# A change to a kernel

A Trainium2 kernel in raw Bass. Each change is traced through the code before it is run; then its result is given, and at the end why.

## The inputs

From the reference program:

~~~python
kernel_name = 'mk_gnn_ffn_d2_gnn_r16_ba2c1b'
~~~

The reference program's inputs, by name, type and shape:

~~~text
x: float32 [3125, 512]
src: int32 [50000]
dst: int32 [50000]
L0_gnn_Ws: float32 [8, 512, 64]
L0_gnn_Wb: float32 [8, 64]
L0_gnn_a_w: float32 [8, 128]
L0_gnn_a_b: float32 [8]
L0_ffn_Wr: float32 [512, 8]
L0_ffn_W1: float32 [8, 512, 128]
L0_ffn_b1: float32 [8, 128]
L0_ffn_W2: float32 [8, 128, 512]
L0_ffn_b2: float32 [8, 512]
L1_gnn_W_l: float32 [512, 512]
L1_gnn_W_r: float32 [512, 512]
L1_gnn_b: float32 [512]
L1_ffn_gate_w: float32 [64, 512]
L1_ffn_w1: float32 [64, 512, 256]
L1_ffn_w3: float32 [64, 512, 256]
L1_ffn_w2: float32 [64, 256, 512]
L1_ffn_sw1: float32 [512, 512]
L1_ffn_sw3: float32 [512, 512]
L1_ffn_sw2: float32 [512, 512]
~~~

## The kernel

This version passes the check below. Parts that the changes do not touch are left out, as marked.

~~~python
from contextlib import ExitStack
import numpy as np
import concourse.bass as bass
from concourse import mybir
ALU = mybir.AluOpType
ACT = mybir.ActivationFunctionType
AX = mybir.AxisListType
F32 = mybir.dt.float32
BF16 = mybir.dt.bfloat16
I32 = mybir.dt.int32
U32 = mybir.dt.uint32
ds = bass.ds
P = 128
N = 3125
D = 512
KT = D // P
NT = -(-N // P)
# ... lines 18 to 20 left out
H0 = 8
HD = D // H0
SUP = 2
NSUP = -(-E // (P * SUP))
# ... lines 25 to 27 left out
NIT = NSUP + NX
HC = HD + 1
RW = H0 * HC + 2
NI2 = NIT // 2
BIG = 1.0e30
# ... lines 33 to 35 left out
E1, F1, TOP, CAP1 = 64, 256, 2, 1024
# ... lines 37 to 66 left out
def wait(eng, sem, value):
    if not isinstance(value, int) or value > 0:
        eng.wait_ge(sem, value)
# ... lines 70 to 72 left out
    def __init__(self, eng, sem, base=0):
        self.eng, self.sem, self.base, self.n = eng, sem, base, 0
# ... lines 75 to 86 left out
    def sb(self, name, shape, dt=F32):
        return self.ctx.enter_context(self.nc.sbuf_tensor(f"{self.name}_{name}", shape, dt))
    def ps(self, name, shape, dt=F32):
        return self.ctx.enter_context(self.nc.psum_tensor(f"{self.name}_{name}", shape, dt))
    def sem(self, name):
        s = self.ctx.enter_context(self.nc.semaphore(f"{self.name}_{name}"))
        self.sems.append(s.num)
        return s
# ... lines 95 to 131 left out
        ch, vv = Chain(v, self.stat, n * 2), self.nc.vector
# ... lines 133 to 137 left out
        ch, vv = Chain(v, self.inv, n), self.nc.vector
# ... lines 139 to 146 left out
def build(nc, a, out):
# ... lines 148 to 161 left out
    with ExitStack() as top:
        sb = lambda name, shape, dt=F32: top.enter_context(nc.sbuf_tensor(name, shape, dt))
        K = Shared()
        K.ident = sb("ident", [P, P])
        K.iota = sb("iota", [P, P])
        K.ones = sb("ones", [P, P])
        K.part = sb("part", [P, 1])
        K.src = sb("src_of_item", [P, NIT * SUP], I32)
        K.rel = sb("rel_of_item", [P, NIT * SUP])
        K.blk = sb("blk_of_item", [1, NIT], I32)
        K.rdeg = sb("rdeg", [P, NT, 1])
        K.a3 = sb("a3", [P, NT, 3, H0], BF16)
        with nc.sbuf_tensor("acc", [P, NT, RW], F32) as acc:
            phase_first(nc, K, a, tab0, esrc, edst, reld, pend, pqd, acc)
            phase_gat(nc, K, tab0, reld, pend, pqd, acc)
            with nc.sbuf_tensor("logits0", [P, NT, E0], F32) as lg:
# ... lines 178 to 187 left out
        with nc.sbuf_tensor("own", [P, NT, D], F32) as own:
            with nc.sbuf_tensor("acc1", [P, NT, D], F32) as acc:
                phase_aggregate(nc, K, "g1", tab2, acc, a, own)
# ... lines 191 to 198 stand in the diff
    FX = 6
    HB = H0 // 2 * HC
    WHOLE = (NSUP - 1) * SUP * P
    assert 2 * NI2 == NIT and NI2 <= P
    with Phase(nc, "fi") as p:
# ... lines 204 to 211 left out
        xT = p.sb("xT", [P, 2, D])
        row = p.sb("row", [P, RB, RW])
        score = p.sb("score", [P, NT, H0])
        res = p.sb("res", [P, NT, H0])
# ... lines 216 to 225 left out
        nb = p.sb("nb", [NI2, 2])
        dup = p.sb("dup", [NI2, 2, 2])
        di = p.sb("di", [NI2, 2, ND, SUP * P], I32)
        df = p.sb("df", [NI2, 2, ND, SUP * P])
        relf = p.sb("relf", [NI2, 2, SUP * P])
        relb = p.sb("relb", [NI2, 2, SUP * P], BF16)
        pp = p.sb("pp", [NI2, 2, SUP, 4, P])
        psT = [p.ps(f"psT{u}", [P, D]) for u in range(2)]
        psS = [p.ps(f"psS{u}", [P, 2, D]) for u in range(2)]
        psX = p.ps("psX", [P, D])
        psY = p.ps("psY", [P, D])
        psL, psK = psX[0:NI2, 0:NSUP], psX[0:1, 256:256 + NIT]
# ... lines 238 to 243 stand in the diff
        lastb = p.sem("lastb")
        spread = p.sem("spread")
        levels = p.sem("levels")
        counted = p.sem("counted")
        blocks = p.sem("blocks")
        ech = p.sem("ech")
        got = p.gather_sem("got")
        reldone = p.sem("reldone")
        pens = p.sem("pens")
        pst = p.sem("pst")
        rst = p.sem("rst")
        cleared = p.sem("cleared")
        itemt = p.sem("itemt")
        blkread = p.sem("blkread")
        wch = p.sem("wch")
        wready = p.sem("wready")
        xl = [p.sem(f"xl{q}") for q in range(FX)]
        normed = p.sem("normed")
        turned = p.sem("turned")
        copied = p.sem("copied")
        projected = p.sem("projected")
        kept = p.sem("kept")
# ... lines 266 to 269 left out
        def _(g):
# ... lines 271 to 275 left out
            for j in range(3):
                nc.gpsimd.iota(ip[:, j, :], [[NI2, 2]], base=j - 1, channel_multiplier=1,
                               allow_small_or_imprecise_dtypes=True).then_inc(firsts, 1)
            nc.gpsimd.memset(K.ident[:], 0.0).then_inc(idz, 1)
            nc.gpsimd.iota(K.iota[:], [[1, P]], base=0, channel_multiplier=0,
                           allow_small_or_imprecise_dtypes=True).then_inc(consts, 1)
            nc.gpsimd.iota(K.part[:], [[0, 1]], base=0, channel_multiplier=1,
                           allow_small_or_imprecise_dtypes=True).then_inc(consts, 1)
            g.wait_ge(idz, 1)
            nc.gpsimd.affine_select(out=K.ident[:], in_=K.ident[:], compare_op=ALU.not_equal, fill=1.0,
                                    base=0, pattern=[[-1, P]], channel_multiplier=1).then_inc(consts, 1)
            g.wait_ge(counted, 1)
            for q in range(2):
# ... lines 289 to 304 stand in the diff
                m = n - 4
# ... lines 306 to 316 stand in the diff
                            for j, k, e in ((0, 1, P - 1), (1, 3, 0)):
                                s.dma_start(pqd[j, q * NI2 * SUP:(q + 1) * NI2 * SUP].rearrange("(p h) -> p h", h=SUP),
                                            pp[:, q, :, k, e]).then_inc(pst, 16)
# ... lines 320 to 324 left out
        def _(c):
# ... lines 326 to 328 left out
            for t, lo, src in ((edst[0], 1, 0), (edst[2], 0, 1)):
                c.dma_start(rows(flat(t)[lo:lo + WHOLE]), rows(a["dst"][src:src + WHOLE])).then_inc(edge, 16)
# ... lines 331 to 333 left out
            for t, lo, hi, v in ((esrc, E, ESLOT, 0), (edst[1], E, ESLOT, 1), (edst[0], 0, 1, 2), (edst[0], E + 1, ESLOT, 1),
                                 (edst[2], E - 1, ESLOT - 1, 1), (edst[2], ESLOT - 1, ESLOT, 2)):
                c.dma_start(flat(t)[lo:hi].unsqueeze(0), pad[:, v, 0:hi - lo]).then_inc(edge, 16)
# ... lines 337 to 343 left out
            for n in range(NT + 2):
# ... lines 345 to 347 left out
                if 0 <= m < NT:
                    c.wait_ge(ln.ready, m + 1)
                    wait(c, turned, m - 1)
# ... lines 351 to 353 left out
                if 0 <= m < NT:
# ... lines 355 to 357 left out
                    c.wait_ge(turned, m + 1)
                    wait(c, projected, m - 1)
                    nc.scalar.activation(xT[:, m % 2, :], psT[m % 2][:], ACT.Copy).then_inc(copied, 1)
        @b.tensor
        def _(t):
            tens = nc.tensor
            id2 = K.ident[0:NI2, 0:NI2]
            t.wait_ge(consts, 4)
            for n in range(NT + 1):
                if n < NT:
                    t.wait_ge(normed, n + 1)
                    wait(t, copied, n - 1)
                    for kt in range(KT):
# ... lines 371 to 379 stand in the diff
                    wait(t, kept, m - 1)
                    for kt in range(KT):
                        lhs = xT[:, m % 2, kt * P:(kt + 1) * P]
                        tens.matmul(psS[m % 2][:, 0, 0:HB], lhs, w[:, kt, 0:HB], start=(kt == 0), stop=(kt == KT - 1))
# ... lines 384 to 395 stand in the diff
                        for h in range(SUP):
                            cols = slice((q * SUP + h) * NI2, (q * SUP + h + 1) * NI2)
                            tens.transpose(psX[:, cols], df[:, q, 0, h * P:(h + 1) * P], id2)
                            ins = tens.transpose(psY[:, cols], relf[:, q, h * P:(h + 1) * P], id2)
                    ins.then_inc(itemt, 1)
        @b.vector
        def _(v):
            vv = nc.vector
            nc.vector.memset(K.ones[:], 1.0).then_inc(consts, 1)
# ... lines 405 to 408 left out
            def scores_of(kt):
                src = (w[:, kt, 0:H0 * HC].rearrange("p (h c) -> p h c", c=HC) if kt < KT else wb[:])[:, :, 0:HD]
                wc(vv.tensor_tensor(prod[:, kt % 2], src.unsqueeze(1).to_broadcast([P, 2, H0, HD]), halves, ALU.mult))
                own = w[:, kt, 0:H0 * HC].rearrange("p (h c) -> p h c", c=HC)[:, :, HD:HC] if kt < KT else wb[:, :, HD:HC]
# ... lines 413 to 429 stand in the diff
                        ch(vv.tensor_scalar(junk[:], psL, ip[:, j, q:q + 1], 0.0, ALU.is_lt, ALU.add,
                                            accum_out=cnt[:, j, q:q + 1]))
                vv.tensor_copy(cnti[:], cnt[:, 1]).then_inc(counted, 1)
                vv.tensor_tensor(bcol[:], ip[:, 1], cnt[:, 1], ALU.subtract).then_inc(counted, 1)
                v.wait_ge(counted, 2)
# ... lines 435 to 471 stand in the diff
                    ps_of = lambda t: t[:, q * SUP * NI2:(q + 1) * SUP * NI2].rearrange("p (h i) -> p i h", h=SUP)
# ... lines 473 to 481 stand in the diff
                m = n - 1
                if 0 <= m < NT:
                    ln.finish(v, m, m % 2, normed)
                m = n - 3
                if 0 <= m < NT:
                    v.wait_ge(projected, m + 1)
                    wait(v, st[m % RB], 16 * (m // RB))
# ... lines 489 to 504 stand in the diff
OR = 4
HA = 4
def phase_gat(nc, K, tab0, reld, pend, pqd, acc):
    NG = len(GI)
    TG = max(GI) * SUP
    HV = H0 - HA
    HW = RW // 2
    LEAD = max(GI) + 4
# ... lines 513 to 518 stand in the diff
            r = (GS[g] * SUP + j) % RING
            k = min(tiles(g) - j, RING - r)
# ... lines 521 to 523 left out
    with Phase(nc, "g0") as p:
        LV = 2 * H0 * TG + 2
        G = p.sb("G", [P, RING, RW])
        oh = p.sb("oh", [P, OR, SUP, P])
        ot = p.sb("ot", [P, 2, TG * P], BF16)
        pen = p.sb("pen", [P, 2, 4, P])
# ... lines 530 to 532 left out
        pqr = p.sb("pqr", [1, 2, NIT * SUP])
        z = p.sb("z", [P, TG, H0])
# ... lines 535 to 548 stand in the diff
        psP = [p.ps(f"psP{u}", [P, D]) for u in range(2)]
        psZ = psM[:, 0:P]
        psI = psM[:, P:P + 2]
        psC = psM[:, P + 8:3 * P + 10]
        psF = psD[:, 3 * P + 8:3 * P + 8 + H0]
# ... lines 554 to 564 left out
        fch = p.sem("fch")
        fb = p.sem("fb")
# ... lines 567 to 573 stand in the diff
        mch = p.sem("mch")
        dd = p.sem("dd")
# ... lines 576 to 578 left out
        ft = p.sem("ft")
        scl = p.sem("scl")
# ... lines 581 to 591 left out
        def _(s):
            s.dma_start(pqr[:], pqd.rearrange("d t -> (d t)").unsqueeze(0).rearrange("o (d t) -> o d t", d=2)).then_inc(rl, 16)
            for g in range(NG):
                u, T, t0 = g % 2, tiles(g), GS[g] * SUP
                wait(s, td, g - 1)
                s.dma_start(ot[:, u, 0:T * P], reld.rearrange("i e -> (i e)")[t0 * P:(t0 + T) * P]
                            .partition_broadcast(P)).then_inc(ol[u], 16)
                wait(s, dd, g - 1)
                for h in range(H0):
                    s.dma_start(pen[h * T:(h + 1) * T, u], pend[t0:t0 + T]).then_inc(pl[u], 16)
                s.wait_ge(start, 1)
                s.dma_start(heads(pq[:, vb(g), fwd(T)])[:, :, 1:T],
                            pqd[0:1, t0:t0 + T - 1].unsqueeze(1).to_broadcast([1, H0, T - 1])).then_inc(pl[u], 16)
                s.dma_start(heads(pq[:, vb(g), bwd(T)])[:, :, 0:T - 1],
                            pqd[1:2, t0 + 1:t0 + T].unsqueeze(1).to_broadcast([1, H0, T - 1])).then_inc(pl[u], 16)
# ... lines 607 to 614 left out
        def _(t):
            tens = nc.tensor
            def targets(g, i):
# ... lines 618 to 621 left out
                blk = t.value_load(K.blk[0:1, i:i + 1], min_val=0, max_val=NT - 1)
# ... lines 623 to 628 left out
            def turn_scores(g):
# ... lines 630 to 633 left out
                tens.transpose(psZ[0:n, :], zz[:, 0:n], K.ident[:]).then_inc(zt, 1)
            def turn_ends(g):
                n = H0 * tiles(g)
                t.wait_ge(fb, g + 1)
                tens.transpose(psC[0:1, 0:n], F[0:n, P - 1:P], K.ident[0:n, 0:n])
                tens.transpose(psC[0:1, P:P + n], B[0:n, 0:1], K.ident[0:n, 0:n]).then_inc(ct, 1)
            def turn_carries(g):
                T = tiles(g)
# ... lines 642 to 644 left out
                tens.transpose(psI[0:n, 0:1], C[:, fwd(T)], K.ident[0:1, 0:1])
                tens.transpose(psI[0:n, 1:2], C[:, bwd(T)], K.ident[0:1, 0:1]).then_inc(ci, 1)
            def turn_weights(g):
# ... lines 648 to 663 stand in the diff
                    for h in range(SUP):
                        ins = tens.matmul(psA[u][:, f, 0:HW], oh[:, n % OR, h, :], G[:, r + h, f * HW:(f + 1) * HW],
# ... lines 666 to 668 left out
            for i in range(GS[0], GS[1]):
# ... lines 670 to 673 left out
            turn_weights(0)
            for i in range(GS[1], GS[2]):
# ... lines 676 to 688 stand in the diff
                    k = n - max(GS[g] - LEAD, GS[g - 1] - 4)
                    if 0 <= k < GI[g] // 2:
                        targets(g, GS[g] + 2 * k)
                        targets(g, GS[g] + 2 * k + 1)
        @b.scalar
        def _(c):
            sc = nc.scalar
            def weights(g):
                T = tiles(g)
                n = H0 * T
                if g:
                    c.wait_ge(dmd, g)
                    wait(c, ft, g - 1)
                    sc.activation(fx[:], dm[:], ACT.Exp).then_inc(fxd, 1)
# ... lines 703 to 708 stand in the diff
                                        psP[g % 2][:, 0:n].rearrange("p (h t) -> p t h", h=H0)[:, o:o + k, :], ACT.Copy)
                ins.then_inc(pc, 1)
            def scale(n):
                for h in range(SUP):
                    r = (n * SUP + h) % RING
                    for hd in range(HV, H0):
                        x = G[:, r, hd * HC:hd * HC + HD]
# ... lines 716 to 725 stand in the diff
        @b.vector
        def _(v):
            vv = nc.vector
            kz, kf, kc, km = Chain(v, zch), Chain(v, fch), Chain(v, cch), Chain(v, mch)
            vv.memset(V[:], -BIG)
            vv.memset(neg[:], -1.0)
            vv.memset(pq[:], -BIG).then_inc(start, 1)
            v.wait_ge(start, 1)
            def scores(g):
                T = tiles(g)
                n = H0 * T
                v.wait_ge(td, g + 1)
                wait(v, ft, g - 1)
# ... lines 739 to 741 left out
                v.wait_ge(gs[g % 3], 16 * sum(tiles(j) for j in range(g % 3, g + 1, 3)))
# ... lines 743 to 750 left out
            def scans(g):
# ... lines 752 to 755 left out
                vv.tensor_tensor_scan(B[0:n, ::-1], pen[0:n, u, 2, ::-1], F[0:n, ::-1], -BIG, ALU.add, ALU.max).then_inc(fb, 1)
            def carries(g):
                T, w_, t0 = tiles(g), vb(g), GS[g] * SUP
# ... lines 759 to 764 left out
                vv.tensor_tensor_scan(C[:, fwd(T)], pq[:, w_, fwd(T)], V[:, w_, fwd(T)], -BIG, ALU.add, ALU.max)
                vv.tensor_tensor_scan(C[:, bwd(T)][:, ::-1], pq[:, w_, bwd(T)][:, ::-1], V[:, w_, bwd(T)][:, ::-1],
                                      -BIG, ALU.add, ALU.max).then_inc(cr, 1)
# ... lines 768 to 770 left out
                if g:
                    came = heads(V[:, w_, fwd(T)])[:, :, 0]
                    kc(vv.scalar_tensor_tensor(mn[:], heads(C[:, bwd(T)])[:, :, 0], pqr[:, 1, t0:t0 + 1], firsts[:, :, 0],
                                               ALU.add, ALU.max))
# ... lines 775 to 792 stand in the diff
                r = n * SUP % RING
                wait(v, summed, n - OR + 1)
                vv.tensor_tensor(oh[:, n % OR], K.iota[:].unsqueeze(1).to_broadcast([P, SUP, P]),
                                 K.rel[:, n * SUP:(n + 1) * SUP].unsqueeze(2).to_broadcast([P, SUP, P]), ALU.is_equal)
                if n in GS:
                    v.wait_ge(pc, GS.index(n) + 1)
                g = next(g for g in range(NG) if GS[g] <= n < GS[g + 1])
                j = (n - GS[g]) * SUP
                w = psP[g % 2][:, 0:H0 * tiles(g)].rearrange("p (h t) -> p t h", h=H0)[:, j:j + SUP, 0:HV]
                x = G[:, r:r + SUP, 0:HV * HC].rearrange("p t (h c) -> p t h c", c=HC)[:, :, :, 0:HD]
                vv.tensor_tensor(x, x, w.unsqueeze(3).to_broadcast([P, SUP, HV, HD]), ALU.mult).then_inc(ready, 1)
            def add(n):
                u = n % 2
                blk = v.value_load(K.blk[0:1, n:n + 1], min_val=0, max_val=NT - 1)
                wait(v, added, n)
                if n and n in GS:
# ... lines 809 to 812 left out
                    v.wait_ge(ft, g)
                    vv.tensor_tensor(x, x, psF.unsqueeze(2).to_broadcast([P, H0, HC]), ALU.mult).then_inc(scl, 1)
                    v.wait_ge(scl, g)
                v.wait_ge(summed, n + 1)
                a1 = acc[:, ds(blk, 1), :].rearrange("p o (f c) -> p (o f) c", f=2)
                vv.tensor_tensor(a1, a1, psA[u][:, :, 0:HW], ALU.add).then_inc(added, 1)
            def turned_onehots(g):
                u, n = g % 2, tiles(g) * P
                v.wait_ge(ol[u], 16 * (g // 2) + 16)
                vv.tensor_scalar(ot[:, u, 0:n], ot[:, u, 0:n], K.part[:], None, ALU.is_equal).then_inc(od, 1)
# ... lines 823 to 825 left out
            turned_onehots(1)
            carries(0)
# ... lines 828 to 840 stand in the diff
                for g in range(2, NG):
                    if n == max(GS[g] - LEAD, GS[g - 1] - 4):
# ... lines 843 to 846 left out
GQ = 10
OB = 5
def phase_aggregate(nc, K, name, table, acc, a, own):
    with Phase(nc, name) as p:
        G = p.sb("G", [P, GQ, SUP, D])
        oh = p.sb("oh", [P, OB, SUP, P])
        psA = [p.ps(f"psA{u}", [P, D]) for u in range(2)]
        got = [p.gather_sem(f"got{q}") for q in range(GQ)]
# ... lines 855 to 864 left out
        wl = p.sem("wl")
        xl = [p.sem(f"xl{u}") for u in range(2)]
        turned = p.sem("turned")
        copied = p.sem("copied")
        prod = p.sem("prod")
        kept = p.sem("kept")
# ... lines 871 to 895 left out
        def _(g):
            for n in range(NIT):
                q = n % GQ
                wait(g, summed, n - GQ + 1)
                for h in range(SUP):
                    j = n * SUP + h
                    g.indirect_dma_start(G[:, q, h, :], None, table,
                                         bass.IndirectOffsetOnAxis(K.src[:, j:j + 1], 0)).then_inc(got[q], 16)
        @b.sync
        def _(s):
            s.dma_start(wr[:], a["L1_gnn_W_r"].rearrange("(k p) d -> p k d", p=P)).then_inc(wl, 16)
            s.dma_start(bb[:], a["L1_gnn_b"].partition_broadcast(P)).then_inc(wl, 16)
            def turn(k):
                for i, tile, half, u in owns(k):
                    wait(s, turned, i - 1)
# ... lines 911 to 915 left out
        def _(c):
            def turn(k):
                for i, tile, half, u in owns(k):
                    c.wait_ge(turned, i + 1)
                    wait(c, prod, i - 1)
                    nc.scalar.activation(xrT[:, u, :], psU[u][:], ACT.Copy).then_inc(copied, 1)
# ... lines 922 to 925 left out
        def _(t):
            def item(n, k, q):
                u = q % 2
                t.wait_ge(ready, n + 1)
                t.wait_ge(got[q], k * 32 + 32)
# ... lines 931 to 934 left out
            def between(k, q):
                for i, tile, half, u in owns(k):
                    if q == (5, 1)[u]:
# ... lines 938 to 942 left out
                        ins.then_inc(turned, 1)
                    if q == (7, 3)[u]:
                        t.wait_ge(copied, i + 1)
                        wait(t, kept, i - 1)
# ... lines 947 to 950 left out
            t.wait_ge(wl, 32)
            quads(t, item, ((OWN_TURNS, None),), between)
        @b.vector
        def _(v):
            vv = nc.vector
            vv.memset(acc[:], 0.0).then_inc(zero, 1)
# ... lines 957 to 962 left out
            def add(n, k, q):
                u = q % 2
                blk = v.value_load(K.blk[0:1, ds(n, 1)], min_val=0, max_val=NT - 1)
# ... lines 966 to 990 left out
def phase_attend(nc, K, a, acc, xmid, tab1, lg):
    with Phase(nc, "at") as p:
# ... lines 993 to 1001 left out
        wl = p.sem("wl")
# ... lines 1003 to 1005 left out
        turned = p.sem("turned")
# ... lines 1007 to 1015 left out
        def _(s):
            s.dma_start(wr[:], a["L0_ffn_Wr"].rearrange("(kt p) e -> p kt e", p=P)).then_inc(wl, 16)
            def step(n, k, q):
# ... lines 1019 to 1021 left out
                m, km, qm = back(n, k, q, 3, XB)
# ... lines 1023 to 1029 left out
        def _(c):
            def step(n, k, q):
# ... lines 1032 to 1034 left out
                m, km, qm = back(n, k, q, 1, XB)
                um = qm % 2
# ... lines 1037 to 1053 left out
        def _(t):
            t.wait_ge(wl, 16)
            def step(n, k, q):
# ... lines 1057 to 1063 left out
                m, um = n - 1, 1 - u
# ... lines 1065 to 1073 left out
        def _(v):
# ... lines 1075 to 1081 left out
            def step(n, k, q):
# ... lines 1083 to 1099 left out
                m, um = n - 4, u
# ... lines 1101 to 1110 left out
        sb = lambda name, shape, dt=F32: self.ctx.enter_context(self.nc.sbuf_tensor(f"ew_{name}", shape, dt))
# ... lines 1112 to 1128 left out
def phase_route0(nc, K, lg, tab1, sid, a, ew):
# ... lines 1130 to 1133 left out
    S = 16
    with Phase(nc, "r0") as p:
# ... lines 1136 to 1146 left out
        up = p.sb("up", [P, E0], I32)
# ... lines 1148 to 1307 left out
def phase_experts0(nc, K, a, tab1, sid, xmid, ew):
# ... lines 1309 to 1312 left out
    with Phase(nc, "e0") as p:
# ... lines 1314 to 1316 left out
        xT = p.sb("xT", [P, 2, KT, CAP0])
# ... lines 1318 to 1323 left out
        hd = p.sem("hd"); act = p.sem("act"); yd = p.sem("yd"); yb = p.sem("yb"); yr = p.sem("yr"); sca = p.gather_sem("sca")
# ... lines 1325 to 1438 left out
def phase_sage(nc, K, a, acc, own, xmid, tab3, ys, s13, s2, top, tix):
    XB = 4
# ... lines 1441 to 1453 left out
    with Phase(nc, "sg") as p:
# ... lines 1455 to 1460 left out
        xT = p.sb("xT", [P, 2, KT, P])
        h = p.sb("h", [P, 2, D])
        sg = p.sb("sg", [P, 2, D])
# ... lines 1464 to 1473 left out
        wl = p.sem("wl")
# ... lines 1475 to 1483 left out
        turned = p.sem("turned")
        cop = p.sem("cop")
        prod = p.sem("prod")
        hs = p.sem("hs")
        sgd = p.sem("sgd")
# ... lines 1489 to 1658 left out
NW = 4
FT = F1 // P
def phase_moe(nc, K, a, xmid, tab3, xsh, ys, xnT, s13, s2, top, tix, out):
# ... lines 1662 to 1665 left out
    XB = 4
# ... lines 1667 to 1670 left out
    with Phase(nc, "mo") as p:
# ... lines 1672 to 1683 left out
        eX, eH, eU, eY = psA, psB, psY, psR
        with ExitStack() as r1:
            rb = lambda name, shape, dt=F32: r1.enter_context(nc.sbuf_tensor(f"mo_{name}", shape, dt))
# ... lines 1687 to 1689 left out
            oh = rb("oh", [P, TOP, NT, E1], BF16)
# ... lines 1691 to 1720 left out
        xT = p.sb("xT", [P, 2, KT, P])
        sg = p.sb("sg", [P, 2, F1])
        hh = p.sb("hh", [P, 2, F1])
# ... lines 1724 to 1750 left out
        got = [p.gather_sem(f"got{q}") for q in range(NW)]
        wl = [p.sem(f"wl{q}") for q in range(NW)]
        vl = [p.sem(f"vl{q}") for q in range(NW)]
        st = [p.sem(f"st{q}") for q in range(NW)]
        turned = p.sem("turned")
        cop = p.sem("cop")
        up = p.sem("up")
        sgd = p.sem("sgd")
        hd = p.sem("hd")
        ht = p.sem("ht")
        hc = p.sem("hc")
# ... lines 1762 to 1772 left out
        def prev(n, k, q, j):
            return n - j, k + (q - j) // NW, (q - j) % NW
        def n_ok(n, q, j):
            if ended[0]:
                return q < j
            return not isinstance(n, int) or n >= j
# ... lines 1779 to 1792 left out
        def up_load(s, n, k, q, e):
            wait(s, up, n - NW + 1)
            for j, nm in enumerate(("L1_ffn_w1", "L1_ffn_w3")):
                s.dma_start(w13[:, q, :, j * F1:(j + 1) * F1],
                            a[nm][ds(e, 1)].rearrange("o (k p) f -> p (o k) f", p=P)).then_inc(wl[q], 16)
# ... lines 1798 to 1836 left out
        def _(q_):
# ... lines 1838 to 1841 left out
            def gather(n):
                wait(q_, turned, n - NW + 1)
                q_.indirect_dma_start(g[:, n % NW, :], None, tab3,
                                      bass.IndirectOffsetOnAxis(slot[:, n:n + 1], 0)).then_inc(got[n % NW], 16)
# ... lines 1846 to 1860 left out
        def shared_up(t, j, f):
            tiles = groups[j]
# ... lines 1863 to 1880 left out
        def _(t):
# ... lines 1882 to 1890 left out
            def overs():
                t.wait_ge(oqd, 1)
                tens.matmul(psR[1][0:1, 0:P], oq[:], K.ident[:], start=True, stop=True).then_inc(ovd, 1)
# ... lines 1894 to 1899 left out
            def turn():
                t.wait_ge(idd, 1)
                tens.transpose(psR[1][:, 0:NI1], idf[:], K.ident[0:NI1, 0:NI1]).then_inc(idt, 1)
# ... lines 1903 to 1910 left out
            shared_down(t, G1 - 1)
            t.wait_ge(routed, 1)
# ... lines 1913 to 1918 stand in the diff
                    t.wait_ge(cop, m + 1)
                    t.wait_ge(wl[qm], km * 32 + 32)
                    wait(t, hd, m - 1)
                    for kt in range(KT):
                        ins = tens.matmul(eH[um][:], xT[:, um, kt, :], w13[:, qm, kt, :],
                                          start=(kt == 0), stop=(kt == KT - 1))
# ... lines 1925 to 1942 stand in the diff
                    wait(t, yc, m - 1)
                    for c in range(FT):
                        ins = tens.matmul(eY[um][:], hT[:, um, c, :], w2[:, qm, c, :], start=(c == 0), stop=(c == FT - 1))
# ... lines 1946 to 1954 left out
        def _(c_):
            def shared_act(c):
                w_ = len(groups[c // KT]) * P
                c_.wait_ge(ab, c + 1)
                wait(c_, shd, c - 1)
                nc.scalar.activation(ssg[:, c % 2, 0:w_], psA[c % 2][:, 0:w_], ACT.Sigmoid).then_inc(ssd, 1)
            for c in range(G1 * KT):
# ... lines 1962 to 1972 stand in the diff
                    c_.wait_ge(ht, m + 1)
# ... lines 1974 to 1984 stand in the diff
                    c_.dma_start(ys[ds(m * P, P), :], y[:, qm, :]).then_inc(st[qm], 16)
            nt = run(c_, 3, step)
            shared_act(G1 * KT)
            for q in range(NW):
                c_.wait_ge(st[q], nt * 16 + 16)
            nc.scalar.activation(fin[:], K.part[0:1, :], ACT.Copy).then_inc(allst, 1)
# ... lines 1991 to 1993 left out
        def _(v):
# ... lines 1995 to 2022 left out
            vv.tensor_tensor(both[:], oh[:, 0], oh[:, 1], ALU.add).then_inc(bothd, 1)
# ... lines 2024 to 2093 left out
            lo = qf[:, 1].rearrange("p t k -> p (t k)")
# ... lines 2095 to 2126 left out
            def step(n, k, q):
                m, km, qm = prev(n, k, q, 1)
                um = qm % 2
# ... lines 2130 to 2135 left out
                m, km, qm = prev(n, k, q, 2)
                um = qm % 2
# ... lines 2138 to 2188 left out
~~~

## The check

Each version is built for the chip and then run in the instruction-level simulator with its race detector on. The run must end, and the outputs must be finite and agree with the reference within bounds. A version can fail by a data race, a semaphore race, a deadlock, NaN or inf, wrong values, a read of memory that it has not written, or a refusal by the build. The simulator fills memory that was never written with NaN and refuses most reads of bytes that still belong to an earlier tile.

## Change 1, to the kernel above

~~~diff
--- before.py
+++ after.py
@@ -191,8 +191,10 @@
                 phase_sage(nc, K, a, acc, own, xmid, tab3, ys, s13, s2, best, tix)
             phase_moe(nc, K, a, xmid, tab3, xsh, ys, own, s13, s2, best, tix, out)
 XB = 4
-EDGE_AT = 5
+EDGE_AT = 6
 READY_AT = 3
+CL = 2
+LATE = 2
 def phase_first(nc, K, a, tab0, esrc, edst, reld, pend, pqd, acc):
     ND = 4
     RB = 3
@@ -238,6 +240,8 @@
         consts = p.sem("consts")
         idz = p.sem("idz")
         wl = p.sem("wl")
+        wk = [p.sem(f"wk{kt}") for kt in range(KT)]
+        awl = p.sem("awl")
         padr = p.sem("padr")
         edge = p.sem("edge")
         firsts = p.sem("firsts")
@@ -289,16 +293,14 @@
                 for j, t in enumerate((esrc, edst[0], edst[1], edst[2])):
                     g.indirect_dma_start(di[:, q, j, :], None, t,
                                          bass.IndirectOffsetOnAxis(cnti[:, q:q + 1], 0)).then_inc(got, 16)
-            nc.gpsimd.memset(acc[:], 0.0).then_inc(cleared, 1)
-            g.wait_ge(cleared, 1)
             g.wait_ge(got, 2 * ND * 16)
         @b.sync
         def _(s):
             s.dma_start(aw[:].rearrange("p h d -> p (h d)"),
-                        a["L0_gnn_a_w"].rearrange("h d -> (h d)").partition_broadcast(P)).then_inc(wl, 16)
+                        a["L0_gnn_a_w"].rearrange("h d -> (h d)").partition_broadcast(P)).then_inc(awl, 16)
             for kt in range(KT):
                 s.dma_start(w[:, kt, 0:H0 * HC].rearrange("p (h c) -> p h c", c=HC)[:, :, 0:HD],
-                            a["L0_gnn_Ws"][:, kt * P:(kt + 1) * P, :].rearrange("h p d -> p h d")).then_inc(wl, 16)
+                            a["L0_gnn_Ws"][:, kt * P:(kt + 1) * P, :].rearrange("h p d -> p h d")).then_inc(wk[kt], 16)
             s.dma_start(wb[:, :, 0:HD], a["L0_gnn_Wb"].partition_broadcast(P)).then_inc(wl, 16)
             s.dma_start(ab[:], a["L0_gnn_a_b"].partition_broadcast(P)).then_inc(wl, 16)
             for n in range(NT + 4):
@@ -306,11 +308,12 @@
                 if 0 <= m < NT:
                     s.wait_ge(kept, m + 1)
                     s.dma_start(tab0[m * P:(m + 1) * P, :], row[:, m % RB, :]).then_inc(st[m % RB], 16)
-                if n == EDGE_AT + 1:
+                if n == EDGE_AT + 6:
                     s.wait_ge(reldone, 1)
                     s.dma_start(reld.rearrange("(q p) e -> p q e", q=2), relb[:]).then_inc(rst, 16)
-                    s.wait_ge(pens, 1)
-                    for q in range(2):
+                for q in range(2):
+                    if n == EDGE_AT + 9 + 2 * q:
+                        s.wait_ge(pens, q + 1)
                         s.dma_start(pend[q * NI2 * SUP:(q + 1) * NI2 * SUP].rearrange("(p h) j e -> p (h j e)", h=SUP),
                                     pp[:, q].rearrange("p h j e -> p (h j e)")).then_inc(pst, 16)
                         with nc.allow_non_contiguous_dma(reason="one word per tile"):
@@ -371,9 +374,10 @@
                         ins = tens.transpose(psT[n % 2][:, kt * P:(kt + 1) * P], xn[:, n % 2, kt * P:(kt + 1) * P], K.ident[:])
                     ins.then_inc(turned, 1)
                 if n == 1:
+                    t.wait_ge(wready, 1)
+                if n == 2:
                     t.wait_ge(spread, 1)
                     tens.matmul(psL, K.ones[0:1, 0:NI2], b0f[:], start=True, stop=True).then_inc(levels, 1)
-                    t.wait_ge(wready, 1)
                 m = n - 1
                 if 0 <= m < NT:
                     t.wait_ge(copied, m + 1)
@@ -384,12 +388,12 @@
                         ins = tens.matmul(psS[m % 2][:, 1, 0:HB + H0], lhs, w[:, kt, HB:2 * HB + H0],
                                           start=(kt == 0), stop=(kt == KT - 1))
                     ins.then_inc(projected, 1)
-                if n == 2:
+                if n == 4:
                     t.wait_ge(counted, 2)
                     for q in range(2):
                         ins = tens.matmul(psK[:, q * NI2:(q + 1) * NI2], bcol[:, q:q + 1], id2, start=True, stop=True)
                     ins.then_inc(blocks, 1)
-                if n == EDGE_AT + 2:
+                if n == EDGE_AT + 4:
                     t.wait_ge(reldone, 1)
                     t.wait_ge(blkread, 1)
                     for q in range(2):
@@ -413,17 +417,16 @@
                 dst = w[:, kt, H0 * HC:H0 * HC + H0] if kt < KT else cst[:]
                 vv.tensor_reduce(own, prod[:, kt % 2, 0], AX.X, ALU.add)
                 return vv.tensor_reduce(dst, prod[:, kt % 2, 1], AX.X, ALU.add)
-            def columns():
-                v.wait_ge(wl, 16 * (KT + 3))
-                scores_of(0)
-                scores_of(1)
+            def columns(kt):
+                v.wait_ge(wk[kt], 16)
+                return scores_of(kt)
+            def levels_of():
                 v.wait_ge(lastb, 16)
                 v.wait_ge(firsts, 4)
                 ch(vv.tensor_single_scalar(b0i[:], b0i[:], 7, ALU.arith_shift_right))
                 ch(vv.tensor_copy(b0f[:], b0i[:]))
                 vv.scalar_tensor_tensor(b0f[:], b0f[:], float(NT - 1), srow[:], ALU.min, ALU.add).then_inc(spread, 1)
-                scores_of(2)
-                scores_of(3).then_inc(wready, 1)
+            def counts():
                 v.wait_ge(levels, 1)
                 for j in range(3):
                     for q in range(2):
@@ -435,37 +438,51 @@
                 vv.tensor_scalar(nb[:], bcol[:], -float(P), None, ALU.mult)
                 ch(vv.tensor_tensor(dup[:, 0], cnt[:, 0], cnt[:, 1], ALU.is_equal))
                 ch(vv.tensor_tensor(dup[:, 1], cnt[:, 1], cnt[:, 2], ALU.is_equal))
+                v.wait_ge(wl, 32)
                 wc(scores_of(KT))
                 wc(vv.tensor_tensor(cst[:], cst[:], ab[:], ALU.add))
                 wc(vv.memset(row[:, :, H0 * HC:H0 * HC + 1], 1.0))
-            def edges():
-                v.wait_ge(got, 2 * ND * 16)
-                ch(vv.tensor_copy(df[:], di[:]))
-                for q in range(2):
-                    ins = vv.tensor_scalar(relf[:, q], df[:, q, 2], nb[:, q:q + 1], None, ALU.add)
-                ch(ins)
-                vv.tensor_copy(relb[:], relf[:]).then_inc(reldone, 1)
-                for q in range(2):
-                    for k, j in ((0, 1), (2, 3)):
-                        ins = vv.tensor_tensor(pp[:, q, :, k, :], df[:, q, 2].rearrange("p (h e) -> p h e", h=SUP),
-                                               df[:, q, j].rearrange("p (h e) -> p h e", h=SUP), ALU.not_equal)
-                ch(ins)
-                for q in range(2):
-                    vv.tensor_tensor(pp[:, q, 0, 0, 0:1], pp[:, q, 0, 0, 0:1], dup[:, 0, q:q + 1], ALU.max)
-                    ins = vv.tensor_tensor(pp[:, q, SUP - 1, 2, P - 1:P], pp[:, q, SUP - 1, 2, P - 1:P], dup[:, 1, q:q + 1],
-                                           ALU.max)
-                ch(ins)
-                for q in range(2):
-                    ins = vv.tensor_scalar(pp[:, q, :, 0::2, :], pp[:, q, :, 0::2, :], -BIG, None, ALU.mult)
-                ch(ins)
-                for q in range(2):
+            def edges(part):
+                if part == 0:
+                    v.wait_ge(got, 2 * ND * 16)
+                    ch(vv.tensor_copy(df[:], di[:]))
+                if part == 1:
+                    for q in range(2):
+                        ins = vv.tensor_scalar(relf[:, q], df[:, q, 2], nb[:, q:q + 1], None, ALU.add)
+                    ch(ins)
+                    vv.tensor_copy(relb[:], relf[:]).then_inc(reldone, 1)
+                    v.wait_ge(blocks, 1)
+                    vv.tensor_copy(K.blk[:], psK).then_inc(blkread, 1)
+                if part == 2:
+                    for q in range(2):
+                        for k, j in ((0, 1), (2, 3)):
+                            ins = vv.tensor_tensor(pp[:, q, :, k, :], df[:, q, 2].rearrange("p (h e) -> p h e", h=SUP),
+                                                   df[:, q, j].rearrange("p (h e) -> p h e", h=SUP), ALU.not_equal)
+                    ch(ins)
+                if part == 3:
+                    for q in range(2):
+                        vv.tensor_tensor(pp[:, q, 0, 0, 0:1], pp[:, q, 0, 0, 0:1], dup[:, 0, q:q + 1], ALU.max)
+                        ins = vv.tensor_tensor(pp[:, q, SUP - 1, 2, P - 1:P], pp[:, q, SUP - 1, 2, P - 1:P],
+                                               dup[:, 1, q:q + 1], ALU.max)
+                    ch(ins)
+                    for q in range(2):
+                        ins = vv.tensor_scalar(pp[:, q, :, 0::2, :], pp[:, q, :, 0::2, :], -BIG, None, ALU.mult)
+                    ch(ins)
+                if part in (4, 5):
+                    q = part - 4
                     for h in range(SUP):
                         f, r = pp[:, q, h, 0, :], pp[:, q, h, 2, ::-1]
                         vv.tensor_tensor_scan(pp[:, q, h, 1, :], f, f, 0.0, ALU.add, ALU.min)
                         ins = vv.tensor_tensor_scan(pp[:, q, h, 3, ::-1], r, r, 0.0, ALU.add, ALU.min)
-                ins.then_inc(pens, 1)
-                v.wait_ge(blocks, 1)
-                vv.tensor_copy(K.blk[:], psK).then_inc(blkread, 1)
+                    ins.then_inc(pens, 1)
+            def spread_scores(lo, hi):
+                v.wait_ge(kept, hi)
+                s_, r_ = score[:, lo:hi, :], res[:, lo:hi, :]
+                ch(vv.tensor_copy(K.a3[:, lo:hi, 0, :], s_))
+                ch(vv.tensor_tensor(r_, s_, K.a3[:, lo:hi, 0, :], ALU.subtract))
+                ch(vv.tensor_copy(K.a3[:, lo:hi, 1, :], r_))
+                ch(vv.tensor_tensor(r_, r_, K.a3[:, lo:hi, 1, :], ALU.subtract))
+                ch(vv.tensor_copy(K.a3[:, lo:hi, 2, :], r_))
             def items():
                 v.wait_ge(itemt, 1)
                 for q in range(2):
@@ -473,9 +490,16 @@
                     to = slice(q * SUP * NI2, (q + 1) * SUP * NI2)
                     vv.tensor_copy(K.src[:, to].rearrange("p (i h) -> p i h", h=SUP), ps_of(psX))
                     vv.tensor_copy(K.rel[:, to].rearrange("p (i h) -> p i h", h=SUP), ps_of(psY))
+            v.wait_ge(awl, 16)
+            columns(0)
+            columns(1)
             for n in range(NT + 3):
                 if n == READY_AT:
-                    columns()
+                    columns(2)
+                    columns(3).then_inc(wready, 1)
+                    levels_of()
+                if n == READY_AT + 1:
+                    counts()
                 if n < NT:
                     v.wait_ge(xl[n % FX], (n // FX) * 16 + 16)
                     ln.stats(v, n, n % 2, xt[:, n % FX, :])
@@ -489,16 +513,18 @@
                     vv.tensor_tensor(row[:, m % RB, 0:H0 * HC].rearrange("p (g c) -> p g c", g=2), psS[m % 2][:, :, 0:HB],
                                      wb[:].rearrange("p (g h) c -> p g (h c)", g=2), ALU.add)
                     vv.tensor_tensor(score[:, m, :], psS[m % 2][:, 1, HB:HB + H0], cst[:], ALU.add).then_inc(kept, 1)
-                if n == EDGE_AT:
-                    edges()
-                if n == EDGE_AT + 3:
+                if EDGE_AT <= n < EDGE_AT + 6:
+                    edges(n - EDGE_AT)
+                if n == EDGE_AT + 6:
                     items()
-            v.wait_ge(kept, NT)
-            ch(vv.tensor_copy(K.a3[:, :, 0, :], score[:]))
-            ch(vv.tensor_tensor(res[:], score[:], K.a3[:, :, 0, :], ALU.subtract))
-            ch(vv.tensor_copy(K.a3[:, :, 1, :], res[:]))
-            ch(vv.tensor_tensor(res[:], res[:], K.a3[:, :, 1, :], ALU.subtract))
-            ch(vv.tensor_copy(K.a3[:, :, 2, :], res[:]))
+                if n >= EDGE_AT + 7:
+                    lo = (n - EDGE_AT - 7) * CL
+                    ins = vv.memset(acc[:, lo:min(lo + CL, NT), :], 0.0) if lo < NT else None
+                if n == NT + 2 - LATE:
+                    spread_scores(0, NT - LATE)
+            spread_scores(NT - LATE, NT)
+            vv.memset(acc[:, NT - 1:NT, :], 0.0).then_inc(cleared, 1)
+            v.wait_ge(cleared, 1)
 GI = (4,) + (8,) * 26 + (4, 4)
 GS = tuple(sum(GI[:j]) for j in range(len(GI) + 1))
 RING = 40
@@ -513,6 +539,9 @@
     assert GS[-1] == NIT and RING % SUP == 0 and TG * H0 == P
     def tiles(g):
         return GI[g] * SUP
+    def step_of(g, k):
+        early = 2 if g and GI[g - 1] == max(GI) else 0
+        return GS[g] - 4 + k - early
     def runs(g):
         j, out = 0, []
         while j < tiles(g):
@@ -535,14 +564,12 @@
         zz = p.sb("zz", [P, P])
         F = p.sb("F", [P, P])
         B = p.sb("B", [P, P])
-        cin = p.sb("cin", [P, 2])
         df = p.sb("df", [P, P])
         pT = p.sb("pT", [P, P])
         mn = p.sb("mn", [1, H0])
         dm = p.sb("dm", [1, H0])
         fx = p.sb("fx", [1, H0])
         neg = p.sb("neg", [1, H0])
-        ohf = p.sb("ohf", [1, 2, P])
         psA = [p.ps(f"psA{u}", [P, 2, D]) for u in range(2)]
         psD = p.ps("psD", [P, D])
         psM = p.ps("psM", [P, D])
@@ -567,7 +594,6 @@
         ct = p.sem("ct")
         cch = p.sem("cch")
         cr = p.sem("cr")
-        ohd = p.sem("ohd")
         dmd = p.sem("dmd")
         fxd = p.sem("fxd")
         ci = p.sem("ci")
@@ -648,16 +674,18 @@
                 n = H0 * tiles(g)
                 t.wait_ge(pe, g + 1)
                 tens.transpose(psP[g % 2][:, 0:n], pT[0:n, :], K.ident[0:n, 0:n]).then_inc(pt, 1)
-                if g:
-                    t.wait_ge(fxd, g)
-                    t.wait_ge(ohd, g)
-                    wait(t, scl, g - 1)
-                    tens.matmul(psF, K.ones[0:1, :], K.ones[0:1, 0:H0], start=True, stop=False)
-                    tens.matmul(psF, ohf[:, g % 2, :], fx[:], start=False, stop=False)
-                    tens.matmul(psF, ohf[:, g % 2, :], neg[:], start=False, stop=True).then_inc(ft, 1)
+            def factors(g):
+                n = GS[g]
+                t.wait_ge(fxd, g)
+                wait(t, scl, g - 1)
+                tens.matmul(psF, K.ones[0:1, :], K.ones[0:1, 0:H0], start=True, stop=False)
+                tens.matmul(psF, oh[0:1, n % OR, 0, :], fx[:], start=False, stop=False)
+                tens.matmul(psF, oh[0:1, n % OR, 0, :], neg[:], start=False, stop=True).then_inc(ft, 1)
             def item(n):
                 u, r = n % 2, n * SUP % RING
                 t.wait_ge(ready, n + 1)
+                if n and n in GS:
+                    factors(GS.index(n))
                 t.wait_ge(scaled, n + 1)
                 wait(t, added, n - 1)
                 for f in range(2):
@@ -676,13 +704,13 @@
                 targets(1, i)
             for n in range(NIT):
                 for g in range(1, NG):
-                    if n == GS[g] - 4:
+                    if n == step_of(g, 0):
                         turn_scores(g)
-                    if n == GS[g] - 3:
+                    if n == step_of(g, 1):
                         turn_ends(g)
-                    if n == GS[g] - 2:
+                    if n == step_of(g, 2):
                         turn_carries(g)
-                    if n == GS[g] - 1:
+                    if n == min(step_of(g, 4), GS[g] - 1):
                         turn_weights(g)
                 item(n)
                 for g in range(2, NG):
@@ -703,6 +731,8 @@
                 c.wait_ge(dd, g + 1)
                 wait(c, pt, g)
                 sc.activation(pT[0:n, :], df[0:n, :], ACT.Exp).then_inc(pe, 1)
+            def hand_out(g):
+                n = H0 * tiles(g)
                 c.wait_ge(pt, g + 1)
                 for r, o, k in runs(g):
                     ins = sc.activation(G[:, r:r + k, 0:H0 * HC].rearrange("p t (h c) -> p t h c", c=HC)[:, :, :, HD],
@@ -716,10 +746,13 @@
                         ins = sc.activation(x, x, ACT.Copy, scale=G[:, r, hd * HC + HD:(hd + 1) * HC])
                 ins.then_inc(scaled, 1)
             weights(0)
+            hand_out(0)
             for n in range(NIT):
                 for g in range(NG):
-                    if g and n == GS[g] - 1:
+                    if g and n == min(step_of(g, 4), GS[g] - 1):
                         weights(g)
+                    if g and n == min(step_of(g, 5), GS[g] - 1):
+                        hand_out(g)
                     if n == GS[g]:
                         c.wait_ge(pc, g + 1)
                 scale(n)
@@ -775,18 +808,14 @@
                     kc(vv.tensor_tensor(mn[:], mn[:], came, ALU.max))
                     wait(v, fxd, g - 1)
                     vv.tensor_tensor(dm[:], came, mn[:], ALU.subtract).then_inc(dmd, 1)
-                    wait(v, ft, g - 2)
-                    vv.tensor_scalar(ohf[:, g % 2, :], K.iota[0:1, :], K.rel[0:1, t0:t0 + 1], None,
-                                     ALU.is_equal).then_inc(ohd, 1)
                 if g + 1 < NG:
                     kc(vv.scalar_tensor_tensor(heads(V[:, vb(g + 1), fwd(tiles(g + 1))])[:, :, 0], heads(C[:, fwd(T)])[:, :, T - 1],
                                                pqr[:, 0, t0 + T - 1:t0 + T], lasts[:, :, T - 1], ALU.add, ALU.max))
             def merge(g):
                 u, n = g % 2, H0 * tiles(g)
                 v.wait_ge(ci, g + 1)
-                km(vv.tensor_copy(cin[0:n, :], psI[0:n, :]))
-                km(vv.scalar_tensor_tensor(B[0:n, :], pen[0:n, u, 1, :], cin[0:n, 0:1], B[0:n, :], ALU.add, ALU.max))
-                km(vv.scalar_tensor_tensor(B[0:n, :], pen[0:n, u, 3, :], cin[0:n, 1:2], B[0:n, :], ALU.add, ALU.max))
+                km(vv.scalar_tensor_tensor(B[0:n, :], pen[0:n, u, 1, :], psI[0:n, 0:1], B[0:n, :], ALU.add, ALU.max))
+                km(vv.scalar_tensor_tensor(B[0:n, :], pen[0:n, u, 3, :], psI[0:n, 1:2], B[0:n, :], ALU.add, ALU.max))
                 wait(v, pe, g)
                 vv.tensor_tensor(df[0:n, :], psZ[0:n, :], B[0:n, :], ALU.subtract).then_inc(dd, 1)
             def prep(n):
@@ -828,13 +857,13 @@
             merge(0)
             for n in range(NIT + 2):
                 for g in range(1, NG):
-                    if n == GS[g] - 4:
+                    if n == step_of(g, 0):
                         scores(g)
-                    if n == GS[g] - 3:
+                    if n == step_of(g, 1):
                         scans(g)
-                    if n == GS[g] - 2:
+                    if n == step_of(g, 2):
                         carries(g)
-                    if n == GS[g] - 1:
+                    if n == step_of(g, 3):
                         merge(g)
                 if n < NIT:
                     prep(n)
@@ -1913,6 +1942,20 @@
             t.wait_ge(zd, NSH)
             def step(n, k, q):
                 u = q % 2
+                if n_ok(n, q, 0):
+                    t.wait_ge(got[q], k * 16 + 16)
+                    wait(t, cop, n - 1)
+                    for kt in range(KT):
+                        ins = tens.transpose(eX[u][:, kt * P:(kt + 1) * P], g[:, q, kt * P:(kt + 1) * P], K.ident[:])
+                    ins.then_inc(turned, 1)
+                m, km, qm = prev(n, k, q, 2)
+                um = qm % 2
+                if n_ok(n, q, 2):
+                    t.wait_ge(hd, m + 1)
+                    wait(t, hc, m - 1)
+                    for c in range(FT):
+                        ins = tens.transpose(eU[um][:, c * P:(c + 1) * P], hh[:, um, c * P:(c + 1) * P], K.ident[:])
+                    ins.then_inc(ht, 1)
                 m, km, qm = prev(n, k, q, 1)
                 if n_ok(n, q, 1):
                     um = qm % 2
@@ -1925,18 +1968,6 @@
                     ins.then_inc(up, 1)
                 m, km, qm = prev(n, k, q, 2)
                 um = qm % 2
-                if n_ok(n, q, 2):
-                    t.wait_ge(hd, m + 1)
-                    wait(t, hc, m - 1)
-                    for c in range(FT):
-                        ins = tens.transpose(eU[um][:, c * P:(c + 1) * P], hh[:, um, c * P:(c + 1) * P], K.ident[:])
-                    ins.then_inc(ht, 1)
-                if n_ok(n, q, 0):
-                    t.wait_ge(got[q], k * 16 + 16)
-                    wait(t, cop, n - 1)
-                    for kt in range(KT):
-                        ins = tens.transpose(eX[u][:, kt * P:(kt + 1) * P], g[:, q, kt * P:(kt + 1) * P], K.ident[:])
-                    ins.then_inc(turned, 1)
                 if n_ok(n, q, 2):
                     t.wait_ge(hc, m + 1)
                     t.wait_ge(vl[qm], km * 16 + 16)
@@ -1962,11 +1993,11 @@
                 shared_act(c)
             c_.wait_ge(routed, 1)
             def step(n, k, q):
-                m, km, qm = prev(n, k, q, 1)
-                um = qm % 2
-                if n_ok(n, q, 1):
-                    c_.wait_ge(up, m + 1)
-                    nc.scalar.activation(sg[:, um, :], eH[um][:, 0:F1], ACT.Sigmoid).then_inc(sgd, 1)
+                if n_ok(n, q, 0):
+                    u = q % 2
+                    c_.wait_ge(turned, n + 1)
+                    wait(c_, up, n - 1)
+                    nc.scalar.activation(xT[:, u], eX[u][:].rearrange("p (k t) -> p k t", k=KT), ACT.Copy).then_inc(cop, 1)
                 m, km, qm = prev(n, k, q, 2)
                 um = qm % 2
                 if n_ok(n, q, 2):
@@ -1974,11 +2005,11 @@
                     wait(c_, yd, m - 1)
                     nc.scalar.activation(hT[:, um], eU[um][:, 0:F1].rearrange("p (c t) -> p c t", t=P),
                                          ACT.Copy).then_inc(hc, 1)
-                if n_ok(n, q, 0):
-                    u = q % 2
-                    c_.wait_ge(turned, n + 1)
-                    wait(c_, up, n - 1)
-                    nc.scalar.activation(xT[:, u], eX[u][:].rearrange("p (k t) -> p k t", k=KT), ACT.Copy).then_inc(cop, 1)
+                m, km, qm = prev(n, k, q, 1)
+                um = qm % 2
+                if n_ok(n, q, 1):
+                    c_.wait_ge(up, m + 1)
+                    nc.scalar.activation(sg[:, um, :], eH[um][:, 0:F1], ACT.Sigmoid).then_inc(sgd, 1)
                 m, km, qm = prev(n, k, q, 3)
                 if n_ok(n, q, 3):
                     c_.wait_ge(yc, m + 1)
~~~

### Trace

1. Hunks in order.
- Constants: `EDGE_AT` 5→6, new `CL`, `LATE`.
- Semaphores `wk[kt]`, `awl` added; `aw` and `w` loads leave `wl`.
- The gpsimd memset of `acc` is removed; the sync stores of `reld`, `pend`, `pqd` move, and those of `pend` and `pqd` split by q.
- Tensor, phase_first: `wready` wait stays at n=1, the `psL` matmul goes to n=2, `psK` to n=4, item transposes to `EDGE_AT + 4`=10.
- Vector, phase_first: `columns` is split into `columns(kt)`, `levels_of`, `counts`; `edges` into six parts; `spread_scores`; `acc` memsets in pairs of tiles.
- phase_gat: `step_of`; `cin`, `ohf`, `ohd` dropped; `factors` reads `oh[0:1, n % OR, 0, :]`; `hand_out` split from `weights`; `merge` takes `psI` as scalar.
- phase_moe: tensor and scalar steps reordered.

2. `wl` counts. The former total was 16*(KT+3)=112: `aw`, four `w` slices, `wb`, `ab`. Now `awl` gets 16, each `wk` 16, and `wl` 32. The new waits `v.wait_ge(awl, 16)`, `v.wait_ge(wk[kt], 16)` and `v.wait_ge(wl, 32)` match those totals, all full DMA counts. The counts close; where each wait stands is a separate matter, taken up in step 4.

3. Start-up waits. Does the vector engine reach n=3 without a cycle?
- Vector runs `columns(0)`, `columns(1)`, then n=0,1,2: stats and finishes, giving normed=2 after n=2.
- Tensor n=0 transposes on normed 1; n=1 transposes on normed 2, then stops at `t.wait_ge(wready, 1)`.
- Vector n=3 runs `columns(2)`, then `columns(3).then_inc(wready, 1)`, then `levels_of()`, which needs only `lastb` and `firsts` and increments `spread`.
- Tensor then goes on with m=0: `t.wait_ge(copied, m + 1)`, and projects into `psS[0]`, giving projected=1.
Nothing here needs `counts()`. Vector n=3 therefore arrives at its third section.

4. Who has written the operands of that third section? At n=3 the lines `m = n - 3` and `if 0 <= m < NT:` give m=0. `v.wait_ge(projected, m + 1)` passes at 1, and `wait(v, st[m % RB], 16 * (m // RB))` asks for 0, so no wait is emitted. Next comes `vv.tensor_tensor(row[:, m % RB, 0:H0 * HC]..., psS[m % 2][:, :, 0:HB], wb[:]..., ALU.add)`, reading all H0*HC=8*65=520 words of `wb`.
- `wb[:, :, 0:HD]` is loaded by a sync DMA with `.then_inc(wl, 16)`. The only printed vector wait on it is `v.wait_ge(wl, 32)`, now inside `counts()`.
- `counts()` is called under `if n == READY_AT + 1:`, that is n=4, after this read.

5. Could another wait order that DMA before the read? The read's chain is projected ← wready ← `wk[0..3]`. The `wb` DMA is issued after the `w` DMAs on the same sync queue. The Trainium skill's DMA page says that DMAs on one queue are not ordered by it and that completion is known only from the full semaphore count. Having `wk[3]` at 16 says nothing about `wb`, which was issued later. None of the other printed waits in this chain is on `wl`. The old `columns()` waited on 112 at n=3, before m=0; the new one leaves m=0 uncovered. The suspicion follows through to a failure: an SBUF write by DMA and a vector read that nothing orders.

6. The other operands of m=0.
- `wb[:, :, HD:HC]` (the eight score columns) is written by `wc(scores_of(KT))`, also in `counts()`. The same add reads those columns at n=3, and no printed line writes them earlier.
- `score[:, m, :]` adds `cst[:]`, which the same `scores_of(KT)` and `wc(vv.tensor_tensor(cst[:], cst[:], ab[:], ALU.add))` write at n=4. This is a read before any printed write, one instruction after the `wb` read.
- `kept` becomes 1 and sync may issue `tab0[0:P] <- row[:, 0, :]`. At n=4 `wc(vv.memset(row[:, :, H0 * HC:H0 * HC + 1], 1.0))` writes a column of the same slot with no wait on `st[0]`. That is a second unordered pair, DMA read against vector write.
Lines 405 to 408 are left out and could initialise a buffer, but a memset there would not order the `wb` DMA before the read, and could not supply the right `cst`.

7. The remaining first-phase moves, briefly. At vector n=4 `v.wait_ge(levels, 1)` needs tensor n=2, which needs normed=3 (vector n=3) and spread: available, so no cycle. Tensor n=4 writes `psK` after `counted` 2. Both counted increments stand on vector instructions after the `psL` reads, so the shared bank `psX` is ordered. Item transposes at tensor n=10 wait `reldone` and `blkread`, both raised by `edges(1)` at vector n=7. `items()` at n=12 waits `itemt`; tensor n=10 needs normed 11, given at vector n=11. This closes.

8. `pens` now rises once per q, from parts 4 and 5, at vector n=10 and 11; sync waits q+1 at n=15 and n=17. `acc`: NT=25, loop n to 27, `lo`=(n-13)*2, so n=13..25 covers 0..25, with the last pair clipped. The final memset rewrites tile 24, raises `cleared`, and is waited for. Coverage closes. `spread_scores(0, 23)` at n=25 waits kept 23: the m section at n=25 has just done m=22, so 23 has been issued. This closes.

9. phase_gat. `psI[0:n, 0:1]` as a scalar is one PSUM operand beside SBUF tensors; the Trainium skill's PSUM page exempts pointer scalars from the one-PSUM-input limit. `factors` runs after `t.wait_ge(ready, n + 1)`, which covers `oh[n % OR]`; `fx` is covered by `fxd`, while `neg` is an early memset on the same vector engine. In `add(n)`, `v.wait_ge(ft, g)` comes after `prep(n)` has raised `ready`, since `n < NIT` prep stands earlier in the loop body. For a full group after a full group, `step_of` gives GS-6..GS-2 for k=0..4, with `weights` on scalar at k=4 after `merge` at k=3. No cycle shows in the printed lines.

10. phase_moe. The tensor order is now turn(n), `hh` transpose (n-2), up (n-1), down (n-2). The scalar order is copy(n), `hT` copy (n-2), sigmoid (n-1). Tensor up(n-1) needs cop n, copied one step earlier; scalar copy(n) waits turned n+1 and up n-1, both produced before tensor blocks. No cycle.

11. Forecast. The build has no printed reason to refuse, and the waits let execution reach vector n=3. There the row add for m=0 reads `wb` with no ordering against its DMA, on every schedule, because the wait on `wl` now sits at n=4. The same instruction also reads the unwritten score columns of `wb`, and the next reads unwritten `cst`; a stop on an unwritten read is the close second. The unordered `row` memset against the `tab0` store comes after both. The race on `wb` is ranked first.

Verdict before the run: it fails with a data race (chance of passing: 3 in 100).

### Result

The version failed with a data race.

~~~text
RaceCondition: Single-core race (core 0)
READ(fi_wb) without proper synchronization with prior op WRITE(fi_wb) that updates fi_wl to 16, but this READ only waited on fi_wl >= 0. The prior op is SDMA packets on HWDGE queue of SP (qSPDynamicHW) engines 0,1,2,3,4,5,6,7,8,9,10,11,12,13,14,15 (#5 on engine 0).
Prior Instruction I-99 :  SP DMACopy out=[dt.float32@fi_wb_set:[[520, 128], [65, 8], [1, 64]]] in=[dt.float32@in_L0_gnn_Wb_set:[[0, 128], [64, 8], [1, 64]]] queue=qSPDynamicHW mode=Copy oob_is_err=True cce_op=AluOpType.bypass single_packet=False ant_dge_precooked=True  update:S[fi_wl]+=16
Current Instruction I-912 : DVE TensorTensor wait:S[fi_projected]>=1 out=[dt.float32@fi_row_set:[[1566, 128], [1, 520]]] in=[dt.float32@fi_psS0_set:[[1024, 128], [512, 2], [1, 260]], dt.float32@fi_wb_set:[[520, 128], [1, 520]]] op=AluOpType.add 
~~~

## Trying a fix

Steps 4 to 6 found it: I-912 is the m=0 `row` add, which waited for `fi_projected`>=1 but only `fi_wl`>=0 against I-99, the `wb` load. `wl`, the score columns, `cst` and the `row` memset must all be settled at n=3; `counts()` can stay later.

~~~diff
--- before.py
+++ after.py
@@ -439,4 +439,5 @@
                 ch(vv.tensor_tensor(dup[:, 0], cnt[:, 0], cnt[:, 1], ALU.is_equal))
                 ch(vv.tensor_tensor(dup[:, 1], cnt[:, 1], cnt[:, 2], ALU.is_equal))
+            def biases():
                 v.wait_ge(wl, 32)
                 wc(scores_of(KT))
@@ -499,4 +500,5 @@
                     columns(3).then_inc(wready, 1)
                     levels_of()
+                    biases()
                 if n == READY_AT + 1:
                     counts()
~~~

`biases()` now runs at n=3 before the m=0 add. It waits for both `wl` loads, then chains `wb`'s score columns, `cst` and the `row` memset, so the add and the first store follow them. Sync issues those loads before its loop, so no cycle arises. The chain counts stay in program order. What remains is a fault hidden later, in the reordered groups of phase_gat or in left-out lines; the printed waits show none. Chance of passing: 85 in 100.

The patched version deadlocked.

~~~text
DeadlockException: Deadlock detected!
simulate(): machine quiescent with 6 timeline(s) still parked — deadlock:
  Core 0: DVE waits for PE, PE waits for DVE.
  The program has branches, so an instruction said to be still to come may never run.
  Core 0: DVE is stuck at I-16970 (TensorReduce, kernel.py:774): g0_ft (Sem174) is 26 and must be >= 27. PE I-9294 (Matmult, kernel.py:685) would add 1, but comes 5 instructions after I-9287, where PE is stuck; 1 more instruction would add to it.
  Core 0: PE is stuck at I-9287 (EventSemaphore, just before kernel.py:662): g0_zd (Sem159) is 28 and must be >= 29. DVE I-16976 (TensorScalarPtr, kernel.py:784) would add 1, but comes 4 instructions after I-16970, where DVE is stuck.
[cut]
~~~

### A second try, on top of the first

The first fault is gone; another that it hid now shows. Group 28 follows the four-item group 27, so `step_of(28, 0)` is GS[28]-4 = GS[27]. There DVE's `scores(28)` asks `g0_ft` >= 27. Change 1 moved that increment from `turn_weights(27)`, at GS[27]-1, into `factors(27)` inside `item(GS[27])`. PE reaches it only after `turn_scores(28)`, stuck on `g0_zd` >= 29, and it also needs `prep(GS[27])`, after `scores(28)`. The message is cut. The wait likely keeps `psF` writes off a `psD` read. For this group the `zd` wait itself holds `factors(27)` behind the scores, so only `factors(26)` must precede them. `g - 2` supplies that, without moving steps. Full predecessors keep `g - 1`; group 1 also starts at GS[0], where both asks are empty.

~~~diff
--- before.py
+++ after.py
@@ -771,5 +771,5 @@
                 n = H0 * T
                 v.wait_ge(td, g + 1)
-                wait(v, ft, g - 1)
+                wait(v, ft, g - 1 - (step_of(g, 0) == GS[g - 1]))
                 vv.tensor_reduce(z[:, 0:T, :], psD[:, 0:T * 3 * H0].rearrange("p (t c h) -> p t h c", c=3, h=H0),
                                  AX.X, ALU.add).then_inc(tr, 1)
~~~

`scores(28)` asks for 26, which the message shows reached, then raises `zd`; PE passes `turn_scores(28)` and runs `factors(27)` once `prep(GS[27])` raises `ready`. `weights(28)`, three items later, still waits for `ft` 27, so `fx` is kept. The risk is that left-out lines of `scores` rely on that wait for something other than `psD`, or that a later phase hides another fault; the latter weighs more. Chance of passing: 82 in 100.

The patched version passed the check.

The last run confirms that both faults are gone; the patched version was not run on a chip. The first try alone ended the race, and the second was not run without it. The patch cures both, giving up the later `wl` wait. What the `ft` wait of `scores` protects was guessed at left-out lines. The first try's "the printed waits show none" is false: the printed waits already formed the cycle at g=28.

## Why change 1 failed

The deciding rule for the race is in the Trainium skill's DMA page: a transfer has landed only when its full semaphore increment has arrived, and a place on the same queue is no substitute for that wait. Before the change, `v.wait_ge(wl, 16 * (KT + 3))`, or 112, protected the first trip at n=3.

The second fault follows the rule for a wait: the increment it counts must not depend on work behind that wait. Before the change `turn_weights(27)` raised `ft` one item earlier than `scores(28)` asked for it. An ask of `g - 2` is met by `factors(26)`. `turn_scores(28)` waits for `zd` before `item(GS[27])`, so `factors(27)` stays behind the scores.

A chip would be harmed by the first fault (not run): the failing version forms `cst` and the eight score columns only at n=4, so m=0 uses wrong values even if the DMA lands early.

The trace in hindsight. Steps 4 and 5 decided the race: m=0 at n=3 against the wait at n=4, and no order from `wk[3]`. The recounts agree: 112, 520, NT=25, n=13 to 25.

Step 9's "No cycle shows in the printed lines" is false. It traced only full groups after full ones, and so missed g=28, where `GI[27]` is 4. There `scores(28)` stands before `prep(GS[27])`, while `factors(27)` needs that `prep`. The race stopped the first run before this point; the second run reached it.

The first message settles the `wb` pair and matches the 520-word read. Step 6's further faults (the unwritten `cst` and score columns, the `row` memset against the `tab0` store) were not reported. The patched version has none of them, since `biases()` runs before the first `kept`.

Step 9 placed `add(n)` after `prep(n)` although the call of `add` is left out.

To carry over. When one wait covering several loads is split and moved later, list every operand of the first loop trip that consumes them, biases and derived columns included, and check that each load's full count and each derived write is ordered before its first read. Loads may share a semaphore if the wait asks for their whole total, as `wl` at 32 does. When an increment moves later, check every wait for it at the groups of unusual size too.
